# A change to a kernel

A Trainium2 kernel in raw Bass. Each change is traced through the code before it is run; then its result is given, and at the end why.

## The inputs

From the reference program:

~~~python
kernel_name = 'mk_decoder_preln_d1_seqx_r8_217c9c'
~~~

The reference program's inputs, by name, type and shape:

~~~text
x: float32 [64, 128, 128]
ctx_1024: float32 [64, 77, 128]
mask_BxSxS2_if1: int32 [64, 128, 77]
L0_attn_Wq: float32 [128, 128]
L0_attn_Wk: float32 [128, 128]
L0_attn_Wv: float32 [128, 128]
L0_attn_Wff: float32 [128, 128]
L0_attn_bff: float32 [128]
L0_xattn_Wq: float32 [128, 128]
L0_xattn_bq: float32 [128]
L0_xattn_Wk: float32 [128, 128]
L0_xattn_bk: float32 [128]
L0_xattn_Wv: float32 [128, 128]
L0_xattn_bv: float32 [128]
L0_xattn_Wo: float32 [128, 128]
L0_xattn_bo: float32 [128]
L0_ffn_Wp: float32 [128, 128]
L0_ffn_sim_matrix: float32 [8, 128]
L0_ffn_temperature: float32 []
L0_ffn_W1: float32 [8, 128, 512]
L0_ffn_b1: float32 [8, 512]
L0_ffn_W2: float32 [8, 512, 128]
L0_ffn_b2: float32 [8, 128]
~~~

## The kernel

This version passes the check below. Parts that the changes do not touch are left out, as marked.

~~~python
import concourse.bass as bass
from concourse import mybir
from contextlib import ExitStack
from math import exp, prod
F32 = mybir.dt.float32
F32R = mybir.dt.float32r
BF16 = mybir.dt.bfloat16
I32 = mybir.dt.int32
U32 = mybir.dt.uint32
ALU = mybir.AluOpType
ACT = mybir.ActivationFunctionType
AX = mybir.AxisListType
B, S, D = 64, 128, 128
SC = 77
H, DH = 16, 8
E, F = 8, 512
NS = 4
NB = B // NS
T = NS * S
TC = NS * SC
FC = F // 128
NPAIR = 6
KS = NPAIR * DH
NG = 2
HG = H // NG
GP = 64
KM = GP + KS + 3
CS = SC + KS
# ... lines 29 to 34 stand in the diff
LN_EPS = 1e-5
TS = 512
TQ = TS // 128
DW = D + 2
REGION = B * S + TS
NT = 2 * B * S // TS + E - 1
SPARE = E - 1
RP = B * S // 128
# ... lines 43 to 49 left out
UNITS = 4 * NS
LEAD = 1
STEPS = UNITS + LEAD + 2
BANK = {"q": 0, "k": 0, "cq": 1, "ck": 1, "m": 0, "cm": 0}
VW = 32
OW = VW // NG
# ... lines 56 to 60 left out
NY = 4
# ... lines 62 to 64 left out
class Steps:
    def __init__(self, sem, per, base=0):
        self.sem, self.per, self.base = sem, per, base
    def val(self, block, k=None):
        return block * self.per + (self.base + (self.per if k is None else k))
def program(nc, x, ctx_in, mask, Wq, Wk, Wv, Wff, bff, xWq, xbq, xWk, xbk, xWv, xbv, xWo, xbo,
            Wp, WpT, sim, temp, W12, out):
    ctx = ExitStack()
    with ctx:
# ... lines 74 to 80 left out
        def sem(name, per=1):
            return Steps(ctx.enter_context(nc.semaphore(name)), per)
        def dram(name, shape, dt=F32):
            return nc.dram_tensor(name, shape, dt, kind="Internal").ap()
        x_v = x.rearrange("(n s) p d -> n p s d", s=NS)
        ctx_v = ctx_in.rearrange("(n s) p d -> n p s d", s=NS)
        mask_v = mask.rearrange("(n s) k p -> n k s p", s=NS)
# ... lines 88 to 95 stand in the diff
        mhalf, euler = sb("mhalf", [128, NS]), sb("euler", [128, NS])
        iota8 = sb("iota8", [128, E])
        w_q, w_k, w_v, w_ff = (sb(n, [128, 128]) for n in ("w_q", "w_k", "w_v", "w_ff"))
# ... lines 99 to 110 left out
        big = sb("big", [128, 4, NS * H * VW])
        vaug, cvaug = ([big[:, k + i].rearrange("p (q g w) -> p q g w", g=NG, w=VW) for i in range(2)] for k in (0, 2))
        qkbig = sb("qkbig", [128, 4 * HG * T], BF16)
        cbig = sb("cbig", [128, 2 * H * (TC + T)], BF16)
# ... lines 115 to 119 left out
        cin = sa("cin", [SC, NS, D])
        mk = sa("mk", [SC, NS, S], I32)
        mbT = sa("mbT", [SC, T], BF16)
# ... lines 123 to 125 left out
        xnT = {n: sa(f"xnT_{n}", [128, T]) for n in ("1", "2", "3")}
        cT = sa("cT", [128, TC])
# ... lines 128 to 132 left out
        parts = {n: sa(f"parts_{n}", [128, 3, T], BF16) for n in ("q", "k", "cq")}
        parts["ck"] = sa("parts_ck", [128, 3, TC], BF16)
        parts["m"] = parts["cm"] = sa("parts_m", [3 * H, T], BF16)
        place = {n: (2, 1, 0) if n in ("k", "ck") else (0, 1, 2) for n in parts}
        rest = {n: sa(f"rest_{n}", [128, T]) for n in ("q", "k")}
        rest["cq"] = rest["q"]
        rest["ck"] = sa("rest_ck", [128, TC])
        def stacks(tile, at, rows, heads, cols):
            return [tile[0:rows, at + i * heads * cols:at + (i + 1) * heads * cols].rearrange("p (h t) -> p h t", h=heads)
                    for i in range(2)]
        qs, ks = stacks(qkbig, 0, KM, HG, T), stacks(qkbig, 2 * HG * T, KM, HG, T)
        cks, cqs = stacks(cbig, 0, CR, H, TC), stacks(cbig, 2 * H * TC, CR, H, T)
        negm = {n: sa(f"negm_{n}", [128, NS, H]) for n in ("m", "cm")}
        left = sa("left", [128, NS, H])
# ... lines 147 to 150 left out
        on = dict.fromkeys("sc", sa("on", [128, NS, H, DH]))
# ... lines 152 to 169 left out
        def over(name, old, k=0, dt=F32R, shape=(128, TS)):
# ... lines 171 to 182 left out
        row = [sb(f"row{i}", [128, TQ], I32) for i in range(NY)]
# ... lines 184 to 187 left out
        const_in = sem("const_in")
        ident_ok = sem("ident_ok")
        preset = {n: sem(f"preset_{n}") for n in ("ck", "v", "cv")}
        ones_in = sem("ones_in", 32)
        gate_set, gate_mm, gate_ev = sem("gate_set"), sem("gate_mm"), sem("gate_ev")
# ... lines 193 to 200 left out
        ONE = ("x1T", "x2T", "x3T", "cT", "q", "k", "v", "cq", "ck", "cv", "m", "cm", "onT_s", "onT_c",
               "y_s", "y_c", "pj0", "pj1", "rank")
        filled = {n: sem(f"{n}_filled") for n in ONE}
        drained = {n: sem(f"{n}_drained") for n in ONE}
        for n in ("s", "c"):
            filled[f"oTT_{n}"] = sem(f"oTT_{n}_filled", NO)
            drained[f"oTT_{n}"] = sem(f"oTT_{n}_drained", NO)
        part1 = {n: sem(f"{n}_part1") for n in ("q", "k", "cq", "ck")}
# ... lines 209 to 211 left out
        dumped = {n: sem(f"{n}_dumped", 16) for n in ("q", "k", "cq", "ck")}
        stacked = {n: sem(f"{n}_stacked", 16 * c) for n, c in
                   {"q": NG * len(RUNS), "k": NG * len(RUNS), "cq": NG * len(RUNS), "ck": NG * len(RUNS), "m": NG * 3, "cm": 3}.items()}
        max_f = {n: sem(f"{n}_sc_filled", UNITS) for n in ("m", "cm")}
# ... lines 216 to 231 left out
        wh_ok, wl_ok, vl_ok = follow(part1["q"], 1), follow(drained["q"], 1), sem("vl_ok", 2)
# ... lines 233 to 236 left out
        xT_f, xh_ok, xl_ok = follow(filled["k"], 1), follow(part1["k"], 1), follow(drained["k"], 1)
# ... lines 238 to 240 left out
        filled["xT"], drained["xT"] = xT_f, xl_ok
        filled["back"], drained["back"] = back_f, yo_ok
        y12_in = [follow(s, 32) for s in [x_in, xa_in, c_in, mk_in] + [stacked[n] for n in ("q", "k", "cq", "ck")]]
        first_sum, both_sum = follow(max_ok["m"], 1), follow(max_ok["cm"], 1)
        x3_in, out_st = follow(stacked["m"], 16), sem("out_st", 16)
        CONSTS = [(w_q, Wq), (w_k, Wk), (w_v, Wv), (w_ff, Wff), (cw_q, xWq), (cw_k, xWk), (cw_v, xWv), (cw_o, xWo),
# ... lines 247 to 251 left out
        widths = dict(cnt=E, full=E, tls=E, ends=E, used=E + 1, over=E, pre=E, rest_rows=E, base_i=E, first=1, cum=E * E,
                      more=E * (B * S // TS), past=NT * E, red=NT, iota2=NT, tab_f=2 * NT)
        at = {n: sum(list(widths.values())[:k]) for k, n in enumerate(widths)}
        scrap = sb("scrap", [128, sum(widths.values())])
        cnt, full, tls, ends, used, over, pre, rest_rows, base_i, first_row, cum, more, past, red, iota2, tab_f = (
            scrap[:, at[n]:at[n] + w] for n, w in widths.items())
# ... lines 258 to 275 left out
        def on_(b):
            return not isinstance(b, int) or 0 <= b < NB
        def steps(engine, body, after={}):
            for t in range(-3, NB + 2):
                body(t, t % 2)
                if t in after:
                    after[t]()
        def wait_block(engine, s, b, k=None):
            if on_(b):
                engine.wait_ge(s.sem, s.val(b, k))
        def spare_tile(k):
            row = E * REGION + k * TS
            return xs_d[row:row + TS].rearrange("(p c) w -> p c w", c=TQ)
        with nc.Block() as block:
            @block.sync
            def _(sp):
                def constants():
                    for dst, src in CONSTS[::2]:
# ... lines 294 to 300 stand in the diff
                                 ones[0:3, 0:cols].unsqueeze(1).broadcast_to([3, HG * NS, cols])).then_inc(ones_in.sem, 16)
                def stack(n, b, dst):
                    sp.wait_ge(dumped[n].sem, dumped[n].val(b))
                    for g in range(NG):
                        if n == "k" and b < 2:
                            sp.wait_ge(ident_ok.sem, 7)
                            ones_under(n, dst, GP * g + KS, slice(0, HG))
# ... lines 308 to 314 stand in the diff
                    if n == "ck" and b < 2:
                        for g in range(NG):
                            ones_under(n, dst, CS, slice(g * HG, (g + 1) * HG))
# ... lines 318 to 324 stand in the diff
                    sp.wait_ge(drained["m"].sem, drained["m"].val(b))
                    for g in range(NG):
                        for c in range(3):
                            row, head = GP * g + KS + c, H * c + HG * g
                            sp.dma_start(dst[row:row + 1, :, :], parts["m"][head:head + HG, :]).then_inc(stacked["m"].sem, 16)
                def body(t, par):
                    if on_(t - 1):
                        for n, dst in (("ck", cks), ("cq", cqs)):
                            wait_block(sp, st_f["c"], t - 3)
                            stack_cross(n, t - 1, dst[1 - par])
# ... lines 335 to 337 left out
                    if on_(t - 3):
                        sp.wait_ge(drained["y_c"].sem, drained["y_c"].val(t - 3))
# ... lines 340 to 343 left out
                    if on_(t):
                        wait_block(sp, stacked["ck"], t - 1)
                        sp.nop(nofuse=True)
                        dump("ck", t)
                    if on_(t + 3):
# ... lines 349 to 359 stand in the diff
                        sp.dma_start(xagain[:], x_v[t + 1]).then_inc(xa_in.sem, 16)
                    if t == NB - 1:
                        load(0)
                        load(1)
                    if on_(t):
                        dump("cq", t)
# ... lines 366 to 417 left out
                for i in range(LATE + 2, NT):
# ... lines 419 to 421 left out
                    if i == 8:
                        sp.wait_ge(drained["y_c"].sem, drained["y_c"].val(NB - 1))
# ... lines 424 to 437 left out
            def _(pool):
# ... lines 439 to 492 left out
                def twin(b, row):
                    pool.wait_ge(ln_ok["3"].sem, ln_ok["3"].val(b))
                    nc.gpsimd.tensor_copy(row[:, :, 1, 0:D], row[:, :, 0, 0:D]).then_inc(twin_ok.sem, 1)
# ... lines 496 to 537 left out
                def body(t, par):
                    if on_(t - 2):
                        shares("cm", t - 2)
                    if on_(t):
                        wait_block(pool, drained["y_s"], t - 1)
# ... lines 543 to 548 left out
                    if on_(t - 1):
                        if t == 1:
                            pool.wait_ge(gate_set.sem, 7)
                        wait_block(pool, drained["y_c"], t - 3)
                        pool.wait_ge(drained["y_s"].sem, drained["y_s"].val(t - 1))
# ... lines 554 to 562 left out
                    if on_(t):
                        third("ck", t)
                    if on_(t + 2):
                        pool.wait_ge(drained["k"].sem, drained["k"].val(t + 2))
                        nc.gpsimd.tensor_copy(parts["k"][:, 1, :], rest["k"][:]).then_inc(part2["k"].sem, 1)
# ... lines 568 to 590 left out
                    if on_(t):
# ... lines 592 to 596 left out
                        third("cq", t)
                def places():
                    for tile in cks:
                        nc.gpsimd.tensor_copy(tile[0:SC].rearrange("p h (s k) -> p (h s) k", k=SC),
                                              identb[0:SC, 0:SC].unsqueeze(1).broadcast_to([SC, H * NS, SC]))\
                            .then_inc(preset["ck"].sem, 1)
                def numbers():
                    pool.wait_ge(const_in.sem, 16 * len(CONSTS))
                    pool.wait_ge(gate_set.sem, 4)
                    nc.gpsimd.tensor_tensor(out=sim_rn[:], in0=sim_ss[:], in1=mhalf[0:E, 0:1], op=ALU.pow)\
                        .then_inc(iotas.sem, 1)
                    nc.gpsimd.iota(iota_r[:], pattern=[[REGION, E]], base=0, channel_multiplier=0,
                                   allow_small_or_imprecise_dtypes=True).then_inc(iotas.sem, 1)
                    nc.gpsimd.iota(iota_k[:], pattern=[[TS, S * B // TS]], base=0, channel_multiplier=0,
# ... lines 611 to 619 stand in the diff
                    nc.gpsimd.memset(empty, 0.0).then_inc(fill_ok.sem, 1)
                    pool.wait_ge(fill_ok.sem, 2)
                    nc.gpsimd.iota(empty[:, :, D].bitcast(I32), pattern=[[1, TQ]], base=2 * B * S, channel_multiplier=TQ)\
                        .then_inc(fill_ok.sem, 1)
                steps(pool, body, {-2: numbers, -1: first_spare})
# ... lines 625 to 649 left out
                    for c in range(TQ):
                        scatter(i, c)
            @block.scalar
# ... lines 653 to 659 stand in the diff
                def first(n, b, bias=None):
                    p = parts[n]
                    act.wait_ge(filled[n].sem, filled[n].val(b))
                    src = wb[BANK[n]][0:p.shape[0], 0:p.shape[2]]
                    if bias is None:
                        i = nc.scalar.activation(p[:, place[n][0], :], src, ACT.Copy)
                    else:
                        i = nc.scalar.activation(p[:, place[n][0], :], src, ACT.Identity, bias=bias[:, 0:1])
                    i.then_inc(part1[n].sem, 1)
                def fold(b, dst):
# ... lines 670 to 675 stand in the diff
                def normalise(n, b, src, s):
                    if s == 0:
                        act.wait_ge(ln_nm[n].sem, ln_nm[n].val(b))
# ... lines 679 to 681 left out
                def attend(n, b, rows, scale, between):
                    for u in range(STEPS):
# ... lines 684 to 692 left out
                        between(u)
# ... lines 694 to 698 left out
                def body(t, par):
                    def in_x(u):
                        if 2 <= u < 2 + NS and on_(t + 2):
                            normalise("1", t + 2, xin, u - 2)
                        if u == 4 and on_(t - 3):
                            evac(onT["c"][:], "onT_c", t - 3, 1)
                        if u == 5 and t >= NB and on_(t - 2):
                            evac(parts["cm"][:], "cm", t - 2, 0, rows=3 * H)
                        if u == (5 if t < NB else 7) and on_(t - 1):
                            if t == 1:
                                act.wait_ge(preset["cv"].sem, 4)
                            act.wait_ge(filled["cv"].sem, filled["cv"].val(t - 1))
                            nc.scalar.activation(in_pair(cvaug[1 - par])[0:SC, :, :, 0:DH],
                                                 wb[0][0:SC, :].rearrange("p (q g i) -> p q g i", g=NG, i=DH),
                                                 ACT.Copy).then_inc(drained["cv"].sem, 1)
                        if u == 7 and t < NB and on_(t - 2):
                            evac(parts["cm"][:], "cm", t - 2, 0, rows=3 * H)
                        if u == (8 if t < NB else 6) and on_(t - 2):
                            fold(t - 2, cqs[par])
                        if u == 8 and on_(t + 2):
# ... lines 719 to 724 stand in the diff
                            wait_block(act, dumped["ck"], t - 1)
                            first("ck", t, bk_c)
                        if u == 12 and on_(t + 2):
                            second("q", t + 2)
                        if u == 13 and on_(t + 2):
                            first("k", t + 2)
                        if u == 13 and on_(t):
                            second("ck", t)
                    def in_y(u):
                        if 0 <= u < 0 + NS and on_(t - 3) and t <= NB:
                            norm3(t - 3, u)
                        if u == 4 and on_(t):
                            evac(onT["s"][:], "onT_s", t, 1)
                        if u == gate_of(t)["turned"] and on_(t - 3):
# ... lines 739 to 744 stand in the diff
                            normalise("2", t, x2, u - 10)
                        if u == 13 and on_(t + 2):
                            if t + 2 == 0:
                                act.wait_ge(preset["v"].sem, 4)
                            act.wait_ge(filled["v"].sem, filled["v"].val(t + 2))
                            nc.scalar.activation(in_pair(vaug[par])[:, :, :, 0:DH],
                                                 wb[0][:].rearrange("p (q g i) -> p q g i", g=NG, i=DH),
                                                 ACT.Copy).then_inc(drained["v"].sem, 1)
# ... lines 753 to 756 left out
                        if u == 17 and on_(t):
                            first("cq", t, bq_c)
# ... lines 759 to 762 left out
                    attend("s", t, 128, float(D) ** -0.5, in_x)
                    if t in BURSTS:
                        burst(*BURSTS[t])
                    attend("c", t - 2, SC, float(DH) ** -0.5, in_y)
                    if on_(t):
                        second("cq", t)
# ... lines 769 to 773 left out
                def squares(b, half):
# ... lines 775 to 782 left out
                    nc.scalar.activation(graw[:, 2 * half:2 * half + 2, :], raw, ACT.Copy)\
                        .then_inc(drained[n].sem, 1)
# ... lines 785 to 810 left out
                def tile(i, before, behind, between=None):
                    act.wait_ge(bias_ok.sem, bias_ok.val(i))
                    for c in range(FC):
# ... lines 814 to 818 left out
                        if c == 0 and behind is not None:
                            split_w(behind)
                        if c == 1 and behind is not None:
                            high(behind)
                        if c == 1 and before is not None:
                            add_b2(before)
                        if between is not None:
                            between(i, c)
# ... lines 827 to 834 left out
                def gate():
# ... lines 836 to 839 left out
                steps(act, body, {-1: gate})
# ... lines 841 to 861 left out
            def _(dve):
                def ones_beside(tiles, n, rows):
                    for tile in tiles:
                        nc.vector.memset(tile, 0.0).then_inc(preset[n].sem, 1)
# ... lines 866 to 875 stand in the diff
                        i = nc.vector.bn_stats(lnst[n][:, s, :], src[:, s, :])
                    i.then_inc(ln_st[n].sem, 1)
# ... lines 878 to 882 left out
                def remainder(n, b, bias=None):
                    p, r = parts[n], rest[n]
                    dve.wait_ge(part1[n].sem, part1[n].val(b))
                    src = wb[BANK[n]][0:p.shape[0], 0:p.shape[2]]
                    if bias is None:
                        i = nc.vector.tensor_tensor(out=r[:], in0=src, in1=p[:, place[n][0], :], op=ALU.subtract)
                    else:
                        i = nc.vector.scalar_tensor_tensor(out=r[:], in0=src, scalar=bias[:, 0:1], in1=p[:, place[n][0], :],
                                                           op0=ALU.add, op1=ALU.subtract)
                    i.then_inc(drained[n].sem, 1)
                def maxima(n, b, cols, between):
                    for u in range(STEPS):
                        if on_(b) and u < UNITS:
                            s, half, g = u // 4, u // 2 % 2, u % 2
                            dve.wait_ge(max_f[n].sem, max_f[n].val(b, u + 1))
# ... lines 898 to 904 stand in the diff
                    v = wb[out_bank(b, k)][:].rearrange("p (h w) -> p h w", w=OW)
                    r = rden[n][:, half].rearrange("p s h -> p (s h)")
                    nc.vector.reciprocal(r, v[:, :, DH]).then_inc(rden_ok[n].sem, 1)
                    dve.wait_ge(rden_ok[n].sem, rden_ok[n].val(b, k + 1))
                    nc.vector.tensor_tensor(out=on[n][:, half].rearrange("p s h i -> p (s h) i"), in0=v[:, :, 0:DH],
                                            in1=r.unsqueeze(2).broadcast_to([128, 2 * H, DH]),
                                            op=ALU.mult).then_inc(drained[key].sem, 1)
                def add_residual(n, b, res, dst):
# ... lines 913 to 916 left out
                    nc.vector.tensor_tensor(out=dst[:], in0=wb[1][:].rearrange("p (s d) -> p s d", s=NS), in1=res[:],
                                            op=ALU.add).then_inc(drained[k].sem, 1)
                    dve.wait_ge(drained[k].sem, drained[k].val(b))
                def choose(b):
                    dve.wait_ge(drained["pj0"].sem, drained["pj0"].val(b))
                    dve.wait_ge(drained["pj1"].sem, drained["pj1"].val(b))
# ... lines 923 to 937 left out
                def mark(b):
# ... lines 939 to 941 left out
                    nc.vector.tensor_tensor(out=eq[:].rearrange("p s k e -> p (s k) e"),
                                            in0=iota8[:].unsqueeze(1).broadcast_to([128, 2 * NS, E]),
# ... lines 944 to 959 left out
                def route(b):
# ... lines 961 to 966 left out
                    nc.vector.tensor_tensor(out=base[:], in0=base[:], in1=bank[:, NS * E:(NS + 1) * E], op=ALU.add)\
                        .then_inc(drained["rank"].sem, 1)
# ... lines 969 to 985 left out
                def body(t, par):
                    def in_x(u):
                        if u < NO and on_(t - 3):
                            divide("c", t - 3, u)
                        if u in MASKS and on_(t - 1):
                            masks(t - 1, cqs[1 - par], MASKS.index(u))
                        if u == 6 and on_(t - 3):
                            wait_block(dve, x3_st, t - 4)
                            add_residual("c", t - 3, x2res[1 - par], x3)
                        if u == 7 and on_(t - 3):
                            stats("3", t - 3, x3)
                        if u == 11 and on_(t + 2):
                            wait_block(dve, part3["cq"], t - 1)
                            remainder("q", t + 2)
                        if u == 12 and on_(t):
                            wait_block(dve, part3["ck"], t - 1)
                            remainder("ck", t, bk_c)
                        if u == 14 and on_(t + 2):
                            wait_block(dve, part3["k"], t + 1)
                            remainder("k", t + 2)
                    def in_y(u):
# ... lines 1007 to 1024 left out
                        if u == 18 and on_(t):
                            wait_block(dve, part3["q"], t + 2)
                            remainder("cq", t, bq_c)
# ... lines 1028 to 1039 left out
                    def in_x_too(u):
                        in_x(u)
                        if t - 3 == EARLY_BLOCKS and 0 < u < 10:
# ... lines 1043 to 1049 stand in the diff
                def low(i):
                    dve.wait_ge(xh_ok.sem, xh_ok.val(i))
                    nc.vector.tensor_tensor(out=xl[i % 2], in0=x_bank[:], in1=hi32(xh[i % 2]), op=ALU.subtract)\
# ... lines 1053 to 1069 left out
                def split_both(i):
                    if i == 0:
                        dve.wait_ge(dumped["cq"].sem, dumped["cq"].val(NB - 1))
# ... lines 1073 to 1085 left out
                def result(i):
# ... lines 1087 to 1090 left out
                    nc.vector.tensor_copy(row[k][:], number[par][:]).then_inc(yo_ok.sem, 1)
# ... lines 1092 to 1095 left out
                def tile(i, before, behind, between=None):
                    if between is not None:
                        between(i, -1)
                    low_g(i, 0)
                    if behind is not None:
# ... lines 1101 to 1153 left out
                def tiles_needed(out, at_least):
                    def steps_of():
                        step(nc.vector.tensor_tensor(out=more, in0=cnt.unsqueeze(2).broadcast_to([128, E, S * B // TS]),
                                                     in1=iota_k[:].unsqueeze(1).broadcast_to([128, E, S * B // TS]), op=ALU.is_gt))
# ... lines 1158 to 1160 left out
                def early_counts():
                    step(nc.vector.scalar_tensor_tensor(out=cnt, in0=base[:], scalar=float(1 - TS), in1=iota_r[:],
                                                        op0=ALU.add, op1=ALU.subtract))
                def early_rest():
                    step(nc.vector.tensor_scalar(rest_rows, full, -float(TS), float(REGION), ALU.mult, ALU.add))
                def early_rows():
                    step(nc.vector.scalar_tensor_tensor(out=tab_f[:, 1, 0:EARLY], in0=iota_t[:, 0:EARLY], scalar=float(TS),
# ... lines 1168 to 1170 left out
                def early_left_too():
                    step(nc.vector.tensor_scalar(over, over, float(EARLY), 0.0, ALU.add, ALU.max))
                def early_used():
                    step(nc.vector.tensor_tensor(out=used[:, 0:E], in0=over, in1=full, op=ALU.min))
                def late_pre():
                    step(nc.vector.tensor_scalar(pre, used[:, 1:E + 1], float(TS), float(REGION), ALU.mult, ALU.add))
                def late_first():
                    step(nc.vector.tensor_scalar(first_row, used[:, 0:1], float(TS), None, ALU.mult))
                def late_iota():
                    step(nc.vector.tensor_scalar(iota2[:, 0:NT - EARLY], iota_t[:, 0:NT - EARLY], float(TS), first_row[:, 0:1],
# ... lines 1181 to 1193 left out
                def gate():
                    dve.wait_ge(const_in.sem, 16 * len(CONSTS))
                    nc.vector.reciprocal(itemp[:], temp_b[:]).then_inc(gate_set.sem, 1)
                    dve.wait_ge(gate_set.sem, 2)
                    nc.vector.tensor_tensor_reduce(out=sim_u[:], in0=sim_n[:], in1=sim_n[:], scale=1.0, scalar=0.0,
                                                   op0=ALU.mult, op1=ALU.add, accum_out=sim_sq_sum[:]).then_inc(gate_set.sem, 1)
                    dve.wait_ge(gate_set.sem, 3)
                    nc.vector.tensor_scalar(sim_ss[:], sim_sq_sum[:], L2_EPS2, None, ALU.max).then_inc(gate_set.sem, 1)
                    dve.wait_ge(iotas.sem, 2)
                    nc.vector.tensor_scalar(sim_u[:], sim_n[:], sim_rn[:, 0:1], None, ALU.mult).then_inc(gate_set.sem, 1)
                    nc.vector.tensor_copy(bv_x, bv_c[:, 0:1].broadcast_to([128, 128])).then_inc(gate_set.sem, 1)
                def output_bias():
                    dve.wait_ge(gate_mm.sem, 3)
                    nc.vector.tensor_tensor(out=bo_b[:], in0=bo_b[:], in1=wb[0][:, 0:D], op=ALU.add).then_inc(gate_set.sem, 1)
# ... lines 1208 to 1214 stand in the diff
                def late_counts():
                    step(nc.vector.tensor_tensor(out=cnt, in0=base[:], in1=iota_r[:], op=ALU.subtract))
                def late_tiles():
                    step(nc.vector.tensor_tensor(out=full, in0=tls, in1=used[:, 0:E], op=ALU.subtract))
                def late_rest():
                    step(nc.vector.scalar_tensor_tensor(out=rest_rows, in0=tls, scalar=-float(TS), in1=pre,
# ... lines 1221 to 1226 left out
                def last_block(i, c):
# ... lines 1228 to 1243 left out
                    if i == 10 and c >= 0:
                        if c == 0:
                            dve.wait_ge(drained["rank"].sem, drained["rank"].val(b))
# ... lines 1247 to 1254 left out
                for m in range(MC):
# ... lines 1256 to 1258 left out
                        .then_inc(first_sum.sem, 1)
                    dve.wait_ge(first_sum.sem, first_sum.val(m))
                    nc.vector.tensor_tensor(out=x3a[:, c, :], in0=y1a[:, c, :], in1=y2a[:, c, :], op=ALU.add)\
# ... lines 1262 to 1268 stand in the diff
                    if user[bank] is not None:
                        last, value = user[bank]
                        pe.wait_ge(drained[last].sem, value)
                    user[bank] = (n, drained[n].val(b, k))
# ... lines 1273 to 1278 left out
                def product(n, b, lhsT, rhs, cols):
                    claim(BANK[n], n, b)
                    nc.tensor.matmul(wb[BANK[n]][:, 0:cols], lhsT, rhs, start=True, stop=True).then_inc(filled[n].sem, 1)
# ... lines 1282 to 1287 left out
                def operands(n, half, g, shift):
                    if n in ("m", "s"):
                        return slice(GP * g, GP * g + KS + 3 * shift), 4 * half
                    return slice(0, CR if shift else CS), HG * g + 4 * half
                def scores(n, b, u, qst, kst, cols):
# ... lines 1293 to 1296 left out
                    for j in range(4):
                        i = nc.tensor.matmul(sc_m[u % 2][:, j * cols:(j + 1) * cols], qst[rows, slot + j, s * S:(s + 1) * S],
                                             kst[rows, slot + j, s * cols:(s + 1) * cols], start=True, stop=True)
                    i.then_inc(max_f[n].sem, 1)
                def shifted(n, b, u, qst, kst, cols):
# ... lines 1302 to 1305 left out
                    for j in range(4):
                        i = nc.tensor.matmul(sc_a[u % 2][0:cols, j * S:(j + 1) * S],
                                             kst[rows, slot + j, s * cols:(s + 1) * cols], qst[rows, slot + j, s * S:(s + 1) * S],
                                             start=True, stop=True)
                    i.then_inc(st_f[n].sem, 1)
                def values(n, b, u, va, last):
# ... lines 1312 to 1316 left out
                    for c in range(4):
                        i = nc.tensor.matmul(pv[s // 2][VW * c:VW * (c + 1), slot * S:(slot + 1) * S],
                                             va[:, HG * s + 4 * half + c, g, :],
                                             probs[u % 4][:, c * S:(c + 1) * S], start=(g == 0), stop=(g == 1))
                    i.then_inc(pv_ok[n].sem, 1)
                def beside(attn, maxi, between):
                    for u in range(STEPS):
                        if maxi and u < UNITS:
                            scores(maxi[0], maxi[1], u, *maxi[2:])
                        if attn:
                            n, b, qst, kst, va, cols, last = attn
                            if LEAD <= u < UNITS + LEAD:
                                shifted(n, b, u - LEAD, qst, kst, cols)
# ... lines 1330 to 1336 stand in the diff
                    for s in range(NS):
                        i = nc.tensor.matmul(wb[BANK[n]][0:3 * H, s * S:(s + 1) * S],
                                             third_m[:, s].rearrange("p c h -> p (c h)"), identb[:], start=True, stop=True)
                    i.then_inc(filled[n].sem, 1)
                def outputs_T(n, b, k):
# ... lines 1342 to 1345 left out
                    for slot in range(4):
                        i = nc.tensor.transpose(wb[bank][:, slot * S:(slot + 1) * S],
                                                oT[n][:, k, slot * S:(slot + 1) * S], ident[:])
                    i.then_inc(filled[key].sem, 1)
                def divided_T(n, b):
                    pe.wait_ge(drained[f"oTT_{n}"].sem, drained[f"oTT_{n}"].val(b))
                    transposes(f"onT_{n}", b, 1, [on[n][:, s].rearrange("p h i -> p (h i)") for s in range(NS)], 128)
                def project(n, b, w):
                    pe.wait_ge(drained[f"onT_{n}"].sem, drained[f"onT_{n}"].val(b))
                    by_token(f"y_{n}", b, 1, onT[n], w[:], D, S)
                def body(t, par):
                    def in_x(u):
                        if u < NO and on_(t - 3):
                            outputs_T("c", t - 3, u)
                        if u == 3 and on_(t - 3):
                            divided_T("c", t - 3)
                        if u == 4 and t >= NB and on_(t - 2):
                            maxima_T("cm", t - 2)
                        if u == (4 if t < NB else 6) and on_(t - 1):
                            by_token("cv", t - 1, 0, cT, cw_v[:], D, SC)
                        if u == 5 and on_(t - 3):
                            project("c", t - 3, cw_o)
                        if u == 6 and t < NB and on_(t - 2):
                            maxima_T("cm", t - 2)
                        if u == 8 and on_(t + 2):
                            pe.wait_ge(ln_ok["1"].sem, ln_ok["1"].val(t + 2))
                            transposes("x1T", t + 2, 0, [xn["1"][:, s, :] for s in range(NS)], 128)
                        if u == 9 and on_(t):
                            pe.wait_ge(c_in.sem, c_in.val(t))
# ... lines 1375 to 1380 stand in the diff
                            product("ck", t, cw_k[:], cT[:], TC)
                        if u == 13 and on_(t + 2):
                            product("k", t + 2, w_k[:], xnT["1"][:], T)
                    def in_y(u):
# ... lines 1385 to 1396 left out
                        if u == 12 and on_(t + 2):
                            by_token("v", t + 2, 0, xnT["1"], w_v[:], D, S)
# ... lines 1399 to 1403 left out
                        if u == 16 and on_(t):
                            pe.wait_ge(drained["x2T"].sem, drained["x2T"].val(t))
                            product("cq", t, cw_q[:], xnT["2"][:], T)
                        if t in OPENED and u == OPENED[t][1]:
                            front(OPENED[t][0])
                        if t == NB + 1 and u == 16:
# ... lines 1410 to 1415 stand in the diff
                        pe.wait_ge(drained["v"].sem, drained["v"].val(t))
                        pe.wait_ge(stacked["m"].sem, stacked["m"].val(t))
                        attn = ("s", t, qs[par], ks[par], vaug[par], S, ("c", t - 3))
                    if on_(t + 1):
                        for n in ("q", "k"):
                            pe.wait_ge(stacked[n].sem, stacked[n].val(t + 1))
# ... lines 1422 to 1428 stand in the diff
                        pe.wait_ge(oT_ok["c"].sem, oT_ok["c"].val(t - 3))
                        burst(*BURSTS[t])
                        pe.wait_ge(g_ok.sem, g_ok.val(BURSTS[t][1] - 1))
                    attn = maxi = None
                    wait_block(pe, max_ok["m"], t + 1)
                    if on_(t - 2):
                        pe.wait_ge(drained["cv"].sem, drained["cv"].val(t - 2))
                        pe.wait_ge(stacked["cm"].sem, stacked["cm"].val(t - 2))
                        attn = ("c", t - 2, cqs[par], cks[par], cvaug[par], SC, ("s", t))
                    if on_(t - 1):
                        for n in ("cq", "ck"):
                            pe.wait_ge(stacked[n].sem, stacked[n].val(t - 1))
                        if isinstance(t, int) and t - 1 < 2:
                            pe.wait_ge(ones_in.sem, ones_in.val(2 + t - 1))
                            pe.wait_ge(preset["ck"].sem, t)
                        pe.wait_ge(mask_ok.sem, mask_ok.val(t - 1))
                        maxi = ("cm", t - 1, cqs[1 - par], cks[1 - par], SC)
                    beside(attn, maxi, in_y)
                def gate():
                    pe.wait_ge(drained[user[0][0]].sem, user[0][1])
                    pe.wait_ge(gate_set.sem, 5)
# ... lines 1450 to 1453 left out
                    pe.wait_ge(gate_set.sem, 6)
                    nc.tensor.matmul(wb[0][:, 0:D], bv_x, cw_o[:], start=True, stop=True).then_inc(gate_mm.sem, 1)
                    pe.wait_ge(gate_set.sem, 7)
# ... lines 1457 to 1459 left out
                def gate_scores(b, half):
                    n = f"pj{half}"
                    pe.wait_ge(drained["x3T"].sem, drained["x3T"].val(b))
                    claim(half, n, b)
                    for k in range(2):
                        s = 2 * half + k
                        i = nc.tensor.matmul(wb[half][:, (D + E) * k:(D + E) * (k + 1)], xnT["3"][:, s * S:(s + 1) * S],
# ... lines 1467 to 1611 left out
~~~

## The check

Each version is built for the chip and then run in the instruction-level simulator with its race detector on. The run must end, and the outputs must be finite and agree with the reference within bounds. A version can fail by a data race, a semaphore race, a deadlock, NaN or inf, wrong values, a read of memory that it has not written, or a refusal by the build. The simulator fills memory that was never written with NaN and refuses most reads of bytes that still belong to an earlier tile.

## Change 1, to the kernel above

~~~diff
--- before.py
+++ after.py
@@ -29,6 +29,7 @@
 CR = CS + 3
 WROW = FC * D + F + 8
 NW = 3
+PAD = 32
 MASKS = (4, 5, 9, 13)
 RUNS = ((0, 0), (3, 1), (5, 2))
 MASKED = -(2.0 ** 100)
@@ -88,8 +89,8 @@
         x3_d = dram("x3_d", [B * S, D])
         y12_d = dram("y12_d", [2 * B * S + TS, D])
         x3_v = x3_d.rearrange("(n s p) d -> n p s d", s=NS, p=S)
-        stk = {"q": dram("stk_q", [3, D, T], BF16), "k": dram("stk_k", [3, D, T], BF16),
-               "cq": dram("stk_cq", [3, D, T], BF16), "ck": dram("stk_ck", [3, D, TC], BF16)}
+        stk = {n: [dram(f"stk_{n}{i}", [3, D, cols + PAD], BF16)[:, :, 0:cols] for i in range(2)]
+               for n, cols in (("q", T), ("k", T), ("cq", T), ("ck", TC))}
         xs_d = dram("xs_d", [SLOTS, DW])
         ident = sb("ident", [128, 128])
         identb = sb("identb", [128, 128], BF16)
@@ -294,7 +295,7 @@
                         sp.dma_start(dst[:], src).then_inc(const_in.sem, 16)
                 def dump(n, b):
                     sp.wait_ge(part3[n].sem, part3[n].val(b))
-                    sp.dma_start(stk[n].rearrange("c r t -> r c t"), parts[n][:]).then_inc(dumped[n].sem, 16)
+                    sp.dma_start(stk[n][b % 2].rearrange("c r t -> r c t"), parts[n][:]).then_inc(dumped[n].sem, 16)
                 def ones_under(n, dst, row, heads):
                     cols = dst.shape[2] // NS
                     sp.dma_start(dst[row:row + 3, heads, :].rearrange("c j (s k) -> c (j s) k", k=cols),
@@ -308,7 +309,7 @@
                         for place, skip in RUNS:
                             left = 3 - skip
                             some = slice(0, left) if n == "q" else slice(skip, 3)
-                            row, view = GP * g + DH * place, stk[n][some].rearrange("c (i g j) t -> g (c i) j t", i=DH, g=NG)
+                            row, view = GP * g + DH * place, stk[n][b % 2][some].rearrange("c (i g j) t -> g (c i) j t", i=DH, g=NG)
                             sp.dma_start(dst[row:row + DH * left, :, :], view[g]).then_inc(stacked[n].sem, 16)
                 def stack_cross(n, b, dst):
                     sp.wait_ge(dumped[n].sem, dumped[n].val(b))
@@ -318,7 +319,7 @@
                     for place, skip in RUNS:
                         left = 3 - skip
                         some = slice(0, left) if n == "cq" else slice(skip, 3)
-                        row, view = SC + DH * place, stk[n][some].rearrange("c (i g j) t -> g (c i) j t", i=DH, g=NG)
+                        row, view = SC + DH * place, stk[n][b % 2][some].rearrange("c (i g j) t -> g (c i) j t", i=DH, g=NG)
                         for g in range(NG):
                             sp.dma_start(dst[row:row + DH * left, g * HG:(g + 1) * HG, :], view[g]).then_inc(stacked[n].sem, 16)
                 def fold(b, dst):
@@ -349,11 +350,14 @@
                         wait_block(sp, ln_ok["1"], t + 2)
                         sp.dma_start(xin[:], x_v[t + 3]).then_inc(x_in.sem, 16)
                     if on_(t + 2):
+                        if t + 2 == 1:
+                            sp.wait_ge(max_f["m"].sem, max_f["m"].val(0, 1))
                         for n, dst in (("q", qs), ("k", ks)):
                             wait_block(sp, st_f["s"], t)
                             stack(n, t + 2, dst[par])
                     if on_(t + 1):
-                        fold(t + 1, qs[1 - par])
+                        if t + 1 >= 2:
+                            fold(t + 1, qs[1 - par])
                         wait_block(sp, filled["cT"], t)
                         sp.dma_start(cin[:], ctx_v[t + 1]).then_inc(c_in.sem, 16)
                         wait_block(sp, xres_ok, t)
@@ -611,9 +615,9 @@
                                    allow_small_or_imprecise_dtypes=True).then_inc(iotas.sem, 1)
                     nc.gpsimd.iota(iota_t[:], pattern=[[1, NT]], base=0, channel_multiplier=0,
                                    allow_small_or_imprecise_dtypes=True).then_inc(iotas.sem, 1)
+                def first_spare():
                     pool.wait_ge(ident_ok.sem, 9)
                     places()
-                def first_spare():
                     pool.dma_start(spare_tile(0), fill).then_inc(listed[1].sem, 16)
                 def empty_tile():
                     pool.wait_ge(drained["oTT_c"].sem, drained["oTT_c"].val(NB - 1))
@@ -653,7 +657,6 @@
             def _(act):
                 for dst, src in CONSTS[1::2]:
                     act.dma_start(dst[:], src).then_inc(const_in.sem, 16)
-                act.wait_ge(const_in.sem, 16 * len(CONSTS))
                 def evac(dst, n, b, bank, cols=T, rows=128):
                     act.wait_ge(filled[n].sem, filled[n].val(b))
                     nc.scalar.activation(dst, wb[bank][0:rows, 0:cols], ACT.Copy).then_inc(drained[n].sem, 1)
@@ -670,6 +673,12 @@
                     act.wait_ge(drained["cm"].sem, drained["cm"].val(b))
                     for c in range(3):
                         act.dma_start(dst[CS + c:CS + c + 1, :, :], parts["cm"][H * c:H * (c + 1), :]).then_inc(stacked["cm"].sem, 16)
+                def first_folds(b, dst):
+                    act.wait_ge(drained["m"].sem, drained["m"].val(b))
+                    for g in range(NG):
+                        for c in range(3):
+                            row, head = GP * g + KS + c, H * c + HG * g
+                            act.dma_start(dst[row:row + 1, :, :], parts["m"][head:head + HG, :]).then_inc(stacked["m"].sem, 16)
                 def second(n, b):
                     act.wait_ge(drained[n].sem, drained[n].val(b))
                     nc.scalar.activation(parts[n][:, 1, :], rest[n][:], ACT.Copy).then_inc(part2[n].sem, 1)
@@ -719,6 +728,8 @@
                             evac(xnT["1"][:], "x1T", t + 2, 0)
                         if u == 9 and on_(t):
                             evac(cT[:], "cT", t, 1, TC)
+                        if u == 10 and t == -2:
+                            act.wait_ge(const_in.sem, 16 * len(CONSTS))
                         if u == 10 and on_(t + 2):
                             first("q", t + 2)
                         if u == 11 and on_(t):
@@ -739,6 +750,8 @@
                             turned(t - 3)
                         if u == 7 and on_(t + 1):
                             evac(parts["m"][:], "m", t + 1, 0, rows=3 * H)
+                        if u == 8 and on_(t + 1) and t + 1 < 2:
+                            first_folds(t + 1, qs[1 - par])
                         if u in gate_of(t)["squares"] and on_(t - 3):
                             squares(t - 3, gate_of(t)["squares"].index(u))
                         if 10 <= u < 10 + NS and on_(t):
@@ -866,10 +879,11 @@
                     dve.wait_ge(preset[n].sem, 2)
                     for tile in tiles:
                         nc.vector.memset(in_pair(tile)[0:rows, :, :, DH:DH + 1], 1.0).then_inc(preset[n].sem, 1)
-                ones_beside(vaug, "v", 128)
-                for e in range(E):
-                    i = nc.vector.memset(iota8[:, e:e + 1], float(e))
-                i.then_inc(gate_set.sem, 1)
+                def beside_first():
+                    ones_beside(vaug, "v", 128)
+                    for e in range(E):
+                        i = nc.vector.memset(iota8[:, e:e + 1], float(e))
+                    i.then_inc(gate_set.sem, 1)
                 def stats(n, b, src):
                     wait_block(dve, ln_nm[n], b - 1)
                     for s in range(NS):
@@ -898,7 +912,8 @@
                             nc.vector.tensor_reduce(out=negm[n][:, s, HG * g + 4 * half:HG * g + 4 * half + 4],
                                                     in_=sc_m[u % 2][:, 0:4 * cols].rearrange("p (j k) -> p j k", j=4),
                                                     op=ALU.max, axis=AX.X, negate=True).then_inc(max_ok[n].sem, 1)
-                        between(u)
+                        if between is not None:
+                            between(u)
                 def divide(n, b, k):
                     key, half = f"oTT_{n}", slice(2 * k, 2 * k + 2)
                     dve.wait_ge(filled[key].sem, filled[key].val(b, k + 1))
@@ -1043,7 +1058,10 @@
                             early_table(u)
                         if u == 2 and t in BURSTS:
                             split_both(BURSTS[t][0])
-                    maxima("m", t + 1, S, in_x_too)
+                    if t == -1:
+                        for u in range(STEPS):
+                            in_x(u)
+                    maxima("m", t + 1, S, in_x_too if t != -1 else None)
                     if t in BURSTS:
                         burst(*BURSTS[t])
                     maxima("cm", t - 1, SC, in_y)
@@ -1208,7 +1226,7 @@
                 def beside_and_bias():
                     ones_beside(cvaug, "cv", SC)
                     output_bias()
-                steps(dve, body, {-2: gate, -1: beside_and_bias})
+                steps(dve, body, {-3: beside_first, -2: gate, -1: beside_and_bias})
                 def late_base():
                     stepped()
                     nc.vector.tensor_copy(base_i, base[:]).then_inc(base_seen.sem, 1)
@@ -1262,7 +1280,6 @@
                         .then_inc(both_sum.sem, 1)
             @block.tensor
             def _(pe):
-                pe.wait_ge(const_in.sem, 16 * len(CONSTS))
                 pe.wait_ge(ident_ok.sem, 11)
                 user = [None, None]
                 def claim(bank, n, b, k=None):
@@ -1330,7 +1347,8 @@
                             if u >= LEAD + 2 and u % 2 == 0:
                                 values(n, b, u - LEAD - 3, va, last)
                                 values(n, b, u - LEAD - 2, va, last)
-                        between(u)
+                        if between is not None:
+                            between(u)
                 def maxima_T(n, b):
                     claim(BANK[n], n, b)
                     pe.wait_ge(split[n].sem, split[n].val(b))
@@ -1375,6 +1393,8 @@
                             transposes("cT", t, 1, [cin[:, s, :] for s in range(NS)], 128)
                         if u == 10 and on_(t + 2):
                             pe.wait_ge(drained["x1T"].sem, drained["x1T"].val(t + 2))
+                            if t == -2:
+                                pe.wait_ge(const_in.sem, 16 * len(CONSTS))
                             product("q", t + 2, w_q[:], xnT["1"][:], T)
                         if u == 11 and on_(t):
                             pe.wait_ge(drained["cT"].sem, drained["cT"].val(t))
@@ -1410,6 +1430,9 @@
                             outputs_T("c", NB - 1, 0)
                         if u == 2 and t in BURSTS:
                             back(BURSTS[t][1] - 1)
+                    if t == -1:
+                        for u in range(STEPS):
+                            in_x(u)
                     attn = maxi = None
                     wait_block(pe, max_ok["cm"], t - 2)
                     if on_(t):
@@ -1422,7 +1445,7 @@
                         if isinstance(t, int) and t + 1 < 2:
                             pe.wait_ge(ones_in.sem, ones_in.val(t + 1))
                         maxi = ("m", t + 1, qs[1 - par], ks[1 - par], S)
-                    beside(attn, maxi, in_x)
+                    beside(attn, maxi, in_x if t != -1 else None)
                     if t in BURSTS:
                         pe.wait_ge(max_ok["cm"].sem, max_ok["cm"].val(t - 2))
                         pe.wait_ge(exp_ok["c"].sem, exp_ok["c"].val(t - 3))
~~~

### Trace

1. The hunks, in order.
 - `PAD = 32`. `stk` becomes two DRAM buffers per name with padded row pitch, and `dump`, `stack` and `stack_cross` index it by `b % 2`.
 - SP: a wait on `max_f["m"]` before block 1's q/k stacks. `fold` runs only for blocks 2 and up.
 - Pool: `places()` moves from after t=-2 to after t=-1.
 - ACT: the opening `const_in` wait moves to t=-2, u=10. `first_folds` is added for blocks 0 and 1.
 - DVE: the first memsets move after t=-3. At t=-1 all of `in_x` runs before `maxima`, with `between` None.
 - PE: `const_in` moves to t=-2, u=10. At t=-1 all of `in_x` runs before the waits that precede `beside`.

2. `stk` shapes. For q the pitch is 512+32=544, and c steps 128*544. In `"c (i g j) t -> g (c i) j t"`, i has 8 steps of 16*544, which equals 128*544 in all, so c and i still merge. For ck the pitch is 308+32=340 and the same holds. The dump writes columns 0:cols and the stack reads exactly those, so the pad is never read. Block 0 uses buffer 0, block 1 buffer 1, block 2 buffer 0 again. Every indexed use agrees.

3. `const_in`. Does anything on PE or ACT read a constant sooner? At t=-3, `on_(t+2)` is on_(-1), false. At t=-2 the printed work before u=10 is normalise, the x1T transposes and the evac of x1T. `ident` is covered by `ident_ok` 11. `w_q` is first read after the new PE wait. `bk_c` is first used at t=0, after ACT's new wait. The order is sound in the printed lines.

4. Presets. `beside_first` runs after t=-3 on DVE, still before `gate` at -2, so `gate_set` keeps its order: iota8 gives 1, reciprocal 2. ACT needs `preset["v"]` 4 at t=-2, u=13, which arrives in time. `places` writes rows 0:SC of `cks`, while `ck` stacks write rows from SC up. PE waits on `preset["ck"]` from t=1. `places` itself needs only `ident_ok` 9. No cycle appears.

5. `first_folds`. ACT evacuates m(0) at t=-1, in_y u=7, and at u=8 waits on `drained["m"]`, then issues six DMAs (96 counts, as `stacked["m"]` = 16*2*3). PE waits on `stacked["m"]`.val(0) at t=0. m(1) follows from PE's later `maxima_T`, so the overwrite of `parts["m"]` comes after that wait. SP's fold(2) needs `drained["m"]`(2), after PE's wait for m(1) at t=1. The two issuers cannot mix counts.

6. `ones_in`. PE waits for 32 before scores of block 0, and block 1's `ones_under` would lift the count to 64. With `in_x` early, could block 1's increments meet block 0's wait? SP now waits for `max_f["m"]`(0,1), which follows PE's waits on `stacked` and `ones_in`. This closes the semaphore question for stacks too.

7. Deadlock at t=-1. PE runs x1T(1), q(1), k(1), then scores(0). Scores(0) needs the stacks of block 0, issued by SP at t=-2. SP's dumps of block 1 need `part3` from q(1) and k(1), whose PE and DVE parts no longer stand behind the scores. SP then waits for the first score. Every link advances.

8. Moving `in_x` on PE skips this wait for block 1's products: `pe.wait_ge(stacked[n].sem, stacked[n].val(t + 1))`, for t=-1 the completion of the q(0) and k(0) stacks. Before, product q(1) at u=10 came after it. Since a stack waits for `dumped`, that also meant that dump q(0) had finished reading `parts["q"]`. Does another line now give that order?

9. The write: at t=-1, u=10, ACT runs `first("q", 1)`, which waits only `filled["q"]`.val(1) and writes `parts["q"][:, 0, :]`. The read: `sp.dma_start(stk[n][b % 2]..., parts[n][:])` for q, b=0. `filled["q"]`(1) comes from PE's product, which waits `drained["x1T"]`(1) and the claim of bank 0. x1T(1) waits `ln_ok["1"]`(1), which rests on `x_in` for block 1.

10. The load of x block 1 is issued by SP at t=-2, just before the stacks. The q/k dump calls are in omitted lines, but must precede the stacks that wait for them on the same queue, and nothing stands between that load and the stacks. So dump q(0) was issued, after `part3["q"]`(0), before x(1)'s load. Issue is all that this gives: `dumped["q"]`(0) is awaited inside `stack`, after the load's issue. The Trainium skill's page "DMA: Bandwidth & Descriptors" says that DMAs on one queue are not FIFO in completion and that only the full semaphore count shows the transfer is done. `x_in` therefore says nothing of dump q(0).

11. Could ACT have another guard? In its printed lines before that point, `wait_block(act, dumped["ck"], t - 1)` concerns ck and is off. `first_folds` for block 0 comes later, in in_y at t=-1. The claim of bank 0 goes through x1T(1), v(0) and k(0), whose drains come from ACT and DVE reading PSUM, not from a DMA. Omitted lines might hold a wait, but none printed does.

12. The same for `rest`. DVE's `remainder("q", 1)` overwrites `rest["q"]` with `part3["cq"]`(-2) off. SP waited `part3["q"]`(0) before issuing x(1)'s load, so the readers of `rest` finished. That one closes. For `parts["k"]`, `first("k", 1)` at u=13 writes while dump k(0) may be open: the same gap as q.

13. Forecast. Shapes, counts and progress hold. The first fault met is ACT's overwrite of `parts["q"]` for block 1 beside the DMA that dumps block 0's, since the early `in_x` on PE runs ahead of the `stacked` waits that ordered them. Simulated timing may well keep the values right, but a race detector should report two unordered accesses. The remaining doubt is a wait in omitted lines.

Verdict before the run: it fails with a data race (chance of passing: 30 in 100).

### Result

The version passed the check. It also gave the right result on a Trainium2 chip.

## Why change 1 passed

A near version failed with a data race:

~~~text
RaceCondition: Single-core race (core 0)
WRITE(stk_q) without proper synchronization with prior op READ(stk_q) that updates q_stacked to 16, but this WRITE only waited on q_stacked >= 0. Both are SDMA packets (numbered per (queue, engine) ring, over the whole run, in the order their producers registered them): prior is packets on HWDGE queue of SP (qSPDynamicHW) engines 0,1,2,3,4,5,6,7,8,9,10,11 (#13 on engine 0); current is packets on HWDGE queue of SP (qSPDynamicHW) engines 0,1,2,3,4,5,6,7,8,9,10,11,12,13,14,15 (#27 on engine 0): the two DMAs spray these bytes over their engines differently (or the simulator does not know which eng [cut]
[cut]
~~~

From that version to this one (the hunks that bear on the fault; one other is left out):

~~~diff
--- before.py
+++ after.py
@@ -90,5 +90,5 @@
         y12_d = dram("y12_d", [2 * B * S + TS, D])
         x3_v = x3_d.rearrange("(n s p) d -> n p s d", s=NS, p=S)
-        stk = {n: dram(f"stk_{n}", [3, D, cols + PAD], BF16)[:, :, 0:cols]
+        stk = {n: [dram(f"stk_{n}{i}", [3, D, cols + PAD], BF16)[:, :, 0:cols] for i in range(2)]
                for n, cols in (("q", T), ("k", T), ("cq", T), ("ck", TC))}
         xs_d = dram("xs_d", [SLOTS, DW])
@@ -296,5 +296,5 @@
                 def dump(n, b):
                     sp.wait_ge(part3[n].sem, part3[n].val(b))
-                    sp.dma_start(stk[n].rearrange("c r t -> r c t"), parts[n][:]).then_inc(dumped[n].sem, 16)
+                    sp.dma_start(stk[n][b % 2].rearrange("c r t -> r c t"), parts[n][:]).then_inc(dumped[n].sem, 16)
                 def ones_under(n, dst, row, heads):
                     cols = dst.shape[2] // NS
@@ -310,5 +310,5 @@
                             left = 3 - skip
                             some = slice(0, left) if n == "q" else slice(skip, 3)
-                            row, view = GP * g + DH * place, stk[n][some].rearrange("c (i g j) t -> g (c i) j t", i=DH, g=NG)
+                            row, view = GP * g + DH * place, stk[n][b % 2][some].rearrange("c (i g j) t -> g (c i) j t", i=DH, g=NG)
                             sp.dma_start(dst[row:row + DH * left, :, :], view[g]).then_inc(stacked[n].sem, 16)
                 def stack_cross(n, b, dst):
@@ -351,4 +351,6 @@
                         sp.dma_start(xin[:], x_v[t + 3]).then_inc(x_in.sem, 16)
                     if on_(t + 2):
+                        if t + 2 == 1:
+                            sp.wait_ge(max_f["m"].sem, max_f["m"].val(0, 1))
                         for n, dst in (("q", qs), ("k", ks)):
                             wait_block(sp, st_f["s"], t)
~~~

The sharpest risk is DRAM reuse. At t=-1 PE runs `product("q", t + 2, ...)` for block 1 before it waits for block 0's stacks, so dump q(1) can be issued while they read. The near version's message shows this: a write of `stk_q` that waited only on `q_stacked >= 0`, against the first stack's read. That read sprays over 12 engines (24 rows) and the dump over 16 (128 rows), so ring order cannot cover it. `stk[n][b % 2]` separates the buffers. Block 2 reuses buffer 0, but its product follows PE's `pe.wait_ge(stacked[n].sem, stacked[n].val(t + 1))` at t=0, which covers blocks 0 and 1.

The wait `sp.wait_ge(max_f["m"].sem, max_f["m"].val(0, 1))` holds block 1's stack and `ones_in` increments until PE has passed block 0's waits. No run of a version with two buffers but without it is shown.

For `parts["q"]`, the dump of block 0 stands ahead of the x(1) load on SP's queue, and both span 128 partitions, hence 16 engines. The Trainium skill's DMA page says that a completed later descriptor implies an earlier one on that engine and queue has finished reading. Likely `x_in` thus orders ACT's overwrite.

The trace in hindsight. Step 10 went wrong: "`x_in` therefore says nothing of dump q(0)." It applied the warning on completion order without separating reads from writes or counting engines. The hazard is an overwrite of a DMA's source, so only the dump's read must be over. The same skill page grants that for an earlier descriptor on the same engine and queue, and its counterexample pairs a one-engine DMA with a 16-engine one. Here `parts[n][:]` and `xin[:]` both give 16 engines, and step 10 itself had placed the dump ahead of the load. Step 13 inherits the error, as does the claim about `parts["k"]` in step 12; step 11 is right that no further guard is printed, but none was needed. Step 2 also stopped at matching indices: "block 2 buffer 0 again" was never tested for order, though PE's `stacked` wait at t=0 closes it. Steps 6 and 8 are sound.

To carry over. When moving work ahead of a semaphore wait exposes a DMA's source to an overwrite, check whether a later awaited DMA on the same queue uses the same engines, since that proves the earlier reads finished. Test each reused DRAM buffer separately, with the engine counts of both DMAs.
